# A change to a kernel

A Trainium2 kernel in Tile for eight cores. Each change is traced through the code before it is run; then its result is given, and at the end why.

## The inputs

From the reference program:

~~~python
kernel_name = 'mk_xattn_ffn_d1_seqx_r8_5ba744'
~~~

The reference program's inputs, by name, type and shape, before any split over the cores:

~~~text
x: bfloat16 [16, 256, 128]
ctx_768: bfloat16 [16, 1601, 96]
L0_xattn_Wq: bfloat16 [128, 1024]
L0_xattn_Wk: bfloat16 [96, 1024]
L0_xattn_Wv: bfloat16 [96, 1024]
L0_xattn_Wo: bfloat16 [1024, 128]
L0_xattn_bo: bfloat16 [128]
L0_ffn_router_weight: bfloat16 [32, 128]
L0_ffn_router_bias: bfloat16 [32]
L0_ffn_gate_w: bfloat16 [32, 64, 128]
L0_ffn_up_w: bfloat16 [32, 64, 128]
L0_ffn_down_w: bfloat16 [32, 128, 64]
L0_ffn_shared_gate_w: bfloat16 [128, 128]
L0_ffn_shared_up_w: bfloat16 [128, 128]
L0_ffn_shared_down_w: bfloat16 [128, 128]
~~~

## The kernel

This version passes the check below.

~~~python
from contextlib import ExitStack
from concourse import bass, mybir
from concourse.bass import MemoryType
from concourse.kernels.custom_comms.mesh import tile_mesh_allgather_device
F32 = mybir.dt.float32
F16 = mybir.dt.float16
BF16 = mybir.dt.bfloat16
ALU = mybir.AluOpType
ACTF = mybir.ActivationFunctionType
ENG = mybir.EngineType
PSUM = MemoryType.PSUM
NK = 1601
NT = 13
TAIL = NK - 12 * 128
SHIFT = 64.0
NV = 13
def input_shard_spec():
    s = ("core_a", "core_b", "hbm")
    return {"x": (s, None, None), "ctx_768": (s, None, None)}
class Background:
    def __init__(self):
        self.reset()
    def reset(self):
        self.step = 0
        self.queue = []
        self.pe = self.dve = self.act = 0
        self.credit = 140
        self.forced = False
        self.done = 0
    def add(self, name, gen, due):
        at = next((k for k, i in enumerate(self.queue) if i[3] > due), len(self.queue))
        self.queue.insert(at, [name, gen, self.step, due])
    def run_one(self, item):
        try:
            pe, dve, wait = next(item[1])
            item[2] = self.step + wait
            self.pe -= pe
            self.dve -= dve
        except StopIteration:
            self.queue.remove(item)
    def fill(self, pe, dve):
        self.pe = min(self.pe + pe, pe)
        self.dve = min(self.dve + dve, dve)
        self.act = min(self.act + self.credit, self.credit)
        while self.pe > 0 and self.dve > 0:
            item = next((i for i in self.queue if i[2] <= self.step), None)
            if item is None:
                return
            self.run_one(item)
    def finish(self, name=None):
        while True:
            last = next((i for i in self.queue if i[0] == name), None)
            if not self.queue or (name and last is None):
                return
            self.forced = True
            self.run_one(next(i for i in self.queue if i is last or not name or not i[0].startswith("post")))
            self.forced = False
def kernel(tc, ins, outs):
    nc = tc.nc
    out = outs[0]
    x_d, ctx_d = ins["x"], ins["ctx_768"]
    with ExitStack() as es:
        cp = es.enter_context(tc.tile_pool(name="const", bufs=1))
        wp = es.enter_context(tc.tile_pool(name="work", bufs=3))
        kp = es.enter_context(tc.tile_pool(name="kt", bufs=NV))
        pp = es.enter_context(tc.tile_pool(name="pt", bufs=4))
        dp = es.enter_context(tc.tile_pool(name="dr", bufs=1, space=MemoryType.DRAM))
        ps_s = es.enter_context(tc.tile_pool(name="ps_s", bufs=3, space=PSUM))
        ps_a = es.enter_context(tc.tile_pool(name="ps_a", bufs=2, space=PSUM))
        ps_m = es.enter_context(tc.tile_pool(name="ps_m", bufs=3, space=PSUM))
        es.enter_context(tc.manual_schedule(engines={ENG.PE, ENG.Activation, ENG.DVE, ENG.Pool}))
        vcopy, acopy = nc.vector.tensor_copy, nc.scalar.copy
        def mm_tile(shape, dt=F32):
            return ps_m.tile(shape, dt, tag="mm", name="mm")
        x_sb = cp.tile([128, 4, 128], BF16, name="x_sb")
        ctx_sb = cp.tile([128, 2, NT, 96], BF16, name="ctx_sb")
        wqT = cp.tile([128, 8, 128], BF16, name="wqT")
        wkT = cp.tile([128, 8, 96], BF16, name="wkT")
        wv_sb = cp.tile([96, 1024], BF16, name="wv_sb")
        wo_sb = cp.tile([128, 8, 128], BF16, name="wo_sb")
        bo_sb = cp.tile([128, 128], BF16, name="bo_sb")
        rb_sb = cp.tile([128, 32], BF16, name="rb_sb")
        rwT_sb = cp.tile([128, 1, 32], BF16, name="rwT_sb")
        gT = cp.tile([128, 17, 128], BF16, name="gT")
        uT = cp.tile([128, 17, 128], BF16, name="uT")
        dT = cp.tile([128, 17, 128], BF16, name="dT")
        d_sb = cp.tile([128, 17, 128], BF16, name="d_sb")
        ld = nc.sync.dma_start
        xv = [x_d[0, :, :].rearrange("(p j) h -> p j h", p=128), x_d[1, :, :].rearrange("(j p) h -> p j h", p=128)]
        cv = [ctx_d[b, 0:1536, :].rearrange("(p j) c -> p j c", p=128) for b in range(2)]
        ldt = nc.sync.dma_start_transpose
        ld(out=x_sb[:, 0:2, :], in_=xv[0])
        ld(out=ctx_sb[:, 0, 0:4, :], in_=cv[0][:, 0:4, :])
        ldt(out=wkT[:, 0:4, :], in_=ins["L0_xattn_Wk"][:, 0:512])
        ldt(out=wqT[:, 0:4, :], in_=ins["L0_xattn_Wq"][:, 0:512])
        ld(out=wv_sb[:], in_=ins["L0_xattn_Wv"][:, :])
        ld(out=ctx_sb[:, 0, 4:12, :], in_=cv[0][:, 4:12, :])
        ld(out=ctx_sb[0:TAIL, 0, 12, :], in_=ctx_d[0, 1536:NK, :])
        ldt(out=wkT[:, 4:8, :], in_=ins["L0_xattn_Wk"][:, 512:1024])
        ldt(out=wqT[:, 4:8, :], in_=ins["L0_xattn_Wq"][:, 512:1024])
        ld(out=x_sb[:, 2:4, :], in_=xv[1])
        ld(out=ctx_sb[:, 1, 0:12, :], in_=cv[1])
        ld(out=ctx_sb[0:TAIL, 1, 12, :], in_=ctx_d[1, 1536:NK, :])
        ldt(out=rwT_sb[:], in_=ins["L0_ffn_router_weight"][:, :])
        ld(out=bo_sb[:], in_=ins["L0_xattn_bo"][:].partition_broadcast(128))
        ld(out=rb_sb[:], in_=ins["L0_ffn_router_bias"][:].partition_broadcast(128))
        ld(out=wo_sb[:], in_=ins["L0_xattn_Wo"][:, :].rearrange("(c p) d -> p c d", p=128))
        ld(out=d_sb[:, 0:16, :].rearrange("p c (k i) -> p (c k) i", k=2),
           in_=ins["L0_ffn_down_w"][:, :, :].rearrange("e h i -> h e i"))
        ld(out=d_sb[:, 16, :], in_=ins["L0_ffn_shared_down_w"][:, :])
        for w, (routed, shared) in ((gT, ("gate_w", "shared_gate_w")), (uT, ("up_w", "shared_up_w"))):
            ldt(out=w[:, 0:16, :].rearrange("h c i -> h (c i)").unsqueeze(1),
                in_=ins["L0_ffn_" + routed][:, :, :].rearrange("e i h -> (e i) h"))
            ldt(out=w[:, 16:17, :], in_=ins["L0_ffn_" + shared][:, :])
        ldt(out=dT[:], in_=d_sb[:].rearrange("h c i -> h (c i)"))
        idb = cp.tile([128, 128], BF16, name="idb")
        idh = cp.tile([128, 128], F16, name="idh")
        idf = cp.tile([128, 128], F32, name="idf")
        warm = cp.tile([128, 512], BF16, name="warm")
        nc.vector.memset(warm[:], 0.0)
        nc.gpsimd.memset(idf[:], 0.0)
        nc.gpsimd.affine_select(out=idf[:], in_=idf[:], compare_op=ALU.not_equal, fill=1.0, base=0,
                                pattern=[[-1, 128]], channel_multiplier=1)
        nhalf = cp.tile([128, 4], F32, name="nhalf")
        nc.gpsimd.memset(nhalf[:], -0.5)
        vcopy(out=idb[:], in_=idf[:])
        vcopy(out=idh[:], in_=idf[:])
        def pe_warm(n, cols=512):
            w = ps_a.tile([128, 512], F32, name="acc", tag="acc")
            for _ in range(n):
                nc.tensor.matmul(w[:, 0:cols], warm[:, 0:128], warm[:, 0:cols], start=True, stop=True)
        pe_warm(6)
        def ln_stats(src, mv, t):
            st = wp.tile([128, 6], F32, name="st", tag="st")
            nc.vector.bn_stats(out=st[:], in_=src)
            nc.vector.bn_aggr(out=mv[:, t, :], in_=st[:])
        def ln_rstd(mv, rs, t0, t1):
            nc.vector.tensor_scalar(out=rs[:, t0:t1], in0=mv[:, t0:t1, 1], scalar1=1e-5, scalar2=None, op0=ALU.add)
            nc.gpsimd.tensor_tensor(out=rs[:, t0:t1], in0=rs[:, t0:t1], in1=nhalf[:, t0:t1], op=ALU.pow)
        def ln_apply(dst, src, mv, rs, t):
            nc.vector.tensor_scalar(out=dst, in0=src, scalar1=mv[:, t, 0:1], scalar2=rs[:, t:t + 1],
                                    op0=ALU.subtract, op1=ALU.mult)
        xn = cp.tile([128, 4, 128], F16, name="xn")
        xnT = cp.tile([128, 512], F16, name="xnT")
        mva = cp.tile([128, 4, 2], F32, name="mva")
        rsa = cp.tile([128, 4], F32, name="rsa")
        def ln1_stats(b):
            for t in (2 * b, 2 * b + 1):
                ln_stats(x_sb[:, t, :], mva, t)
            ln_rstd(mva, rsa, 2 * b, 2 * b + 2)
        def ln1_apply(b):
            for t in (2 * b, 2 * b + 1):
                ln_apply(xn[:, t, :], x_sb[:, t, :], mva, rsa, t)
        def ln1_tr(b, eng):
            pt = mm_tile([128, 256], F16)
            for i in range(2):
                nc.tensor.transpose(pt[:, i * 128:(i + 1) * 128], xn[:, 2 * b + i, :], idh[:])
            eng(out=xnT[:, b * 256:(b + 1) * 256], in_=pt[:])
        ctxT = cp.tile([97, 2, NK], BF16, name="ctxT")
        QP = cp.tile([97, 2, 16, 256], F16, name="QP")
        nc.gpsimd.memset(ctxT[96:97, 0, :], SHIFT)
        nc.gpsimd.memset(QP[96:97, 0, 0:2, :], 0.0)
        def ctx_transpose(b, j0, j1, eng):
            pt = mm_tile([96, 1024], BF16)
            for j in range(j0, j1):
                n = 128 if j < 12 else TAIL
                nc.tensor.transpose(pt[:, (j - j0) * 128:(j - j0) * 128 + n], ctx_sb[0:n, b, j, :],
                                    idb[0:n, 0:n])
            n = min(NK, j1 * 128) - j0 * 128
            eng(out=ctxT[0:96, b, j0 * 128:j0 * 128 + n], in_=pt[:, 0:n])
        Am = cp.tile([128, 16, 96], F16, name="Am")
        def a_mm(p0, p1, e1, e2):
            n = p1 - p0
            ms = [mm_tile([128, 4, 96]) for _ in range(2)]
            for p in range(p0, p1):
                for sd in range(2):
                    o = sd * 64
                    nc.tensor.matmul(ms[sd][:, p - p0, :], wqT[o:o + 64, p, :], wkT[o:o + 64, p, :],
                                     start=True, stop=True)
            av = Am[:].rearrange("c (p s) d -> c p s d", s=2)
            for sd, e in enumerate((e1, e2)):
                e(out=av[:, p0:p1, sd, :], in_=ms[sd][:, 0:n, :])
        def q_proj(b, p):
            if (b, p) == (0, 0):
                for i, eng in enumerate((acopy, vcopy)):
                    m = mm_tile([96, 256])
                    nc.tensor.matmul(m[:], Am[:, i, :], xnT[:, 0:256], start=True, stop=True)
                    eng(out=QP[0:96, b, i, :], in_=m[:])
            else:
                m = mm_tile([96, 2, 256])
                for i in range(2):
                    nc.tensor.matmul(m[:, i, :], Am[:, 2 * p + i, :], xnT[:, b * 256:(b + 1) * 256], start=True, stop=True)
                vcopy(out=QP[0:96, b, 2 * p:2 * p + 2, :], in_=m[:])
        VT = {}
        def v_alloc(b, p):
            VT[b, p] = kp.tile([128, NT, 2, 65], F16, name="vt", tag="vt")
            nc.gpsimd.memset(VT[b, p][:, :, :, 64:65], 1.0)
        def v_proj(b, p, c, eng=None):
            v = VT[b, p]
            j0, j1 = 4 * c, min(4 * c + 4, NT)
            n = 128 if c < 3 else TAIL
            m = mm_tile([128, 4, 2, 64])
            for j in range(j0, j1):
                nc.tensor.matmul(m[0:n, j - j0, :, :], ctxT[0:96, b, j * 128:j * 128 + n],
                                 wv_sb[:, p * 128:(p + 1) * 128], start=True, stop=True)
            (eng or vcopy)(out=v[0:n, j0:j1, :, 0:64], in_=m[0:n, 0:j1 - j0, :, :])
        ln1_stats(0)
        ctx_transpose(0, 0, 4, acopy)
        pe_warm(2)
        a_mm(0, 1, acopy, acopy)
        ln1_apply(0)
        ln1_tr(0, vcopy)
        v_alloc(0, 0)
        q_proj(0, 0)
        v_proj(0, 0, 0, acopy)
        pe_warm(2)
        sel = cp.tile([32, 2048], F16, name="sel")
        tiny = cp.tile([128, 32], F32, name="tiny")
        gs_t = [cp.tile([128, 8], F32, name="gs%d" % t) for t in range(4)]
        def late_consts():
            nc.gpsimd.memset(sel[:], 1.0)
            nc.gpsimd.affine_select(out=sel[:], in_=sel[:], compare_op=ALU.is_ge, fill=0.0, base=0,
                                    pattern=[[1, 2048]], channel_multiplier=-64)
            nc.gpsimd.affine_select(out=sel[:], in_=sel[:], compare_op=ALU.is_ge, fill=0.0, base=63,
                                    pattern=[[-1, 2048]], channel_multiplier=64)
            nc.gpsimd.memset(onesf[:], 1.0)
            nc.gpsimd.iota(tiny[:], pattern=[[-1, 32]], base=0, channel_multiplier=0,
                           allow_small_or_imprecise_dtypes=True)
            nc.gpsimd.tensor_scalar(out=tiny[:], in0=tiny[:], scalar1=1e-20, scalar2=0.0, op0=ALU.mult, op1=ALU.add)
            for t in range(4):
                nc.gpsimd.memset(gs_t[t][:], -3e38)
        rwT = cp.tile([128, 32], F32, name="rwT")
        xb = cp.tile([128, 4, 128], F32, name="xb")
        rbf = cp.tile([128, 32], F32, name="rbf")
        def small_prep():
            nc.gpsimd.tensor_scalar(out=rwT[:], in0=rwT_sb[:, 0, :], scalar1=0.5, scalar2=0.0, op0=ALU.mult, op1=ALU.add)
            for t in range(4):
                nc.gpsimd.tensor_tensor(out=xb[:, t, :], in0=x_sb[:, t, :], in1=bo_sb[:], op=ALU.add)
            nc.gpsimd.tensor_scalar(out=rbf[:], in0=rb_sb[:], scalar1=2.0, scalar2=1.0, op0=ALU.mult, op1=ALU.add)
        nc.gpsimd.memset(QP[96:97, 0, 2:16, :], 0.0)
        nc.gpsimd.memset(ctxT[96:97, 1, :], SHIFT)
        nc.gpsimd.memset(QP[96:97, 1, :, :], 0.0)
        bg = Background()
        def g_q(b, p):
            q_proj(b, p)
            yield 262, 598, 0
        def g_v(b, p):
            while bg.done < 8 * b + p - NV + 1:
                yield 0, 0, 1
            v_alloc(b, p)
            for c in range(4):
                v_proj(b, p, c)
                yield (264, 598, 0) if c < 3 else (66, 200, 0)
        def g_start():
            ctx_transpose(0, 4, 8, vcopy)
            yield 264, 600, 0
            v_proj(0, 0, 1)
            yield 264, 598, 0
            ctx_transpose(0, 8, 13, vcopy)
            yield 330, 700, 0
            v_proj(0, 0, 2)
            yield 264, 598, 0
            v_proj(0, 0, 3)
            yield 66, 200, 0
        def g_a(p0, p1):
            a_mm(p0, p1, vcopy, vcopy)
            yield 100 * (p1 - p0), 800, 0
        def g_b1():
            ln1_stats(1)
            yield 0, 700, 3
            ln1_apply(1)
            yield 0, 400, 1
            ln1_tr(1, vcopy)
            yield 131, 330, 0
            for j0, j1 in ((0, 4), (4, 8), (8, 12), (12, 13)):
                ctx_transpose(1, j0, j1, vcopy)
                yield 264, 598, 0
        def g_w():
            late_consts()
            small_prep()
            yield 0, 0, 8
            m = mm_tile([128, 32])
            nc.tensor.matmul(m[:], onesf[:], rwT[:], start=True, stop=True)
            nc.vector.scalar_tensor_tensor(out=rwT[:], in0=m[:], scalar=-1.0 / 128, in1=rwT[:], op0=ALU.mult, op1=ALU.add)
            yield 66, 100, 0
        OT = [cp.tile([128, 8, 128], F16, name="oT%d" % t) for t in range(4)]
        RL = cp.tile([128, 64], F32, name="RL")
        fin_a = cp.tile([128, 386], BF16, name="fin_a")
        fin_b = cp.tile([64, 256], BF16, name="fin_b")
        rl_used = [0]
        class Unit:
            def __init__(self, b, tiles, p):
                self.b, self.tiles, self.p = b, tiles, p
                self.nq = len(tiles)
                self.w = 128 * self.nq
                self.per = 2 // self.nq
                self.q0 = (tiles[0] % 2) * 128
                self.steps = [list(range(j, min(j + self.per, 12))) for j in range(0, 12, self.per)] + [[12]]
                self.acc = None
                self.sims, self.pts = {}, {}
            def rows(self, i):
                return 128 if self.steps[i][0] < 12 else TAIL
            def sim(self, i):
                if i == 0:
                    bg.finish("q%d_%d" % (self.b, self.p))
                s = ps_s.tile([128, self.per, 2, self.w], F32, name="s", tag="s")
                n = self.rows(i)
                for k, j in enumerate(self.steps[i]):
                    nc.tensor.matmul(s[0:n, k, :, :], ctxT[:, self.b, j * 128:j * 128 + n],
                                     QP[:, self.b, 2 * self.p:2 * self.p + 2, self.q0:self.q0 + self.w],
                                     start=True, stop=True)
                self.sims[i] = s
            def exp(self, i):
                n, nj = self.rows(i), len(self.steps[i])
                pt = pp.tile([128, self.per, 2, self.w], BF16, name="pt", tag="pt")
                nc.scalar.activation(out=pt[0:n, 0:nj, :, :], in_=self.sims.pop(i)[0:n, 0:nj, :, :], func=ACTF.Exp,
                                     scale=0.125)
                self.pts[i] = pt
            def av(self, i):
                if self.acc is None:
                    bg.finish("v%d_%d" % (self.b, self.p))
                    self.acc = ps_a.tile([128, 4, 128], F32, name="acc", tag="acc")
                n, pt = self.rows(i), self.pts.pop(i)
                for k, j in enumerate(self.steps[i]):
                    for h in range(2):
                        for t in range(self.nq):
                            nc.tensor.matmul(self.acc[:, h * self.nq + t, 0:65], pt[0:n, k, h, t * 128:t * 128 + 128],
                                             VT[self.b, self.p][0:n, j, h, :],
                                             start=(j == 0 and h == 0 and t == 0), stop=(j == 12),
                                             skip_group_check=True)
                if i == len(self.steps) - 1:
                    self.norm()
            def norm(self):
                bg.done += 1
                nq, ns = self.nq, 2 * self.nq
                rl = RL[:, rl_used[0]:rl_used[0] + ns]
                rl_used[0] += ns
                nc.vector.reciprocal(out=rl, in_=self.acc[:, 0:ns, 64])
                on = wp.tile([128, 2, 2, 64], F16, name="on", tag="on")
                nc.vector.tensor_tensor(
                    out=on[:, 0:nq, :, :].rearrange("q t h d -> q h t d"),
                    in0=self.acc[:, 0:ns, 0:64].rearrange("q (h t) d -> q h t d", t=nq),
                    in1=rl.rearrange("q (h t) -> q h t", t=nq).unsqueeze(3).to_broadcast([128, 2, nq, 64]),
                    op=ALU.mult)
                def g():
                    yield 0, 100, 3
                    tp = mm_tile([128, nq, 128], F16)
                    for i in range(nq):
                        nc.tensor.transpose(tp[:, i, :], on[:, i, :, :], idh[:])
                    for i, t in enumerate(self.tiles):
                        vcopy(out=OT[t][:, self.p, :], in_=tp[:, i, :])
                    yield 66 * nq, 200 * nq, 0
                bg.add("fin%d_%d" % (self.tiles[0], self.p), g(), -1)
        posts = {}
        def post_bufs(nt, key):
            n = nt * 128
            if key in posts:
                posts[key]["routed"] = 0
                return posts[key]
            posts[key] = dict(
                key=key, nt=nt, n=n, routed=0,
                x1=cp.tile([128, nt, 128], F32, name="x1" + key),
                xn2=cp.tile([128, nt, 128], F32, name="xn2" + key),
                xnTf=cp.tile([128, n], F32, name="xnTf" + key),
                xnTh=cp.tile([128, n], F16, name="xnTh" + key),
                wT=cp.tile([32, n], F16, name="wT" + key),
                hid=cp.tile([128, 17, n], F16, name="hid" + key),
                mv=cp.tile([128, 2, 2], F32, name="mv" + key),
                rs=cp.tile([128, 2], F32, name="rs" + key))
            if key != "t":
                posts[key]["wd"] = dp.tile([32, n], F16, name="wd" + key)
                posts[key]["wb"] = cp.tile([128, 16, n], F16, name="wb" + key)
            return posts[key]
        def wo_mm(y, t, c):
            nc.tensor.matmul(y, OT[t][:, c, :], wo_sb[:, c, :], start=(c == 0), stop=(c == 7))
        def x1_stats(B, i, t, y):
            nc.vector.tensor_tensor(out=B["x1"][:, i, :], in0=y, in1=xb[:, t, :], op=ALU.add)
            ln_stats(B["x1"][:, i, :], B["mv"], i)
        def x1_transpose(B):
            tp = mm_tile([128, 512])
            for i in range(B["nt"]):
                nc.tensor.transpose(tp[:, i * 128:(i + 1) * 128], B["xn2"][:, i, :], idf[:])
            return tp[:, 0:B["n"]]
        def g_wo(B, tiles):
            for i, t in enumerate(tiles):
                y = mm_tile([128, 128])
                for c in range(4):
                    wo_mm(y[:], t, c)
                yield 264, 0, 0
                for c in range(4, 8):
                    wo_mm(y[:], t, c)
                x1_stats(B, i, t, y[:])
                yield 264, 500, 0
            nt = len(tiles)
            ln_rstd(B["mv"], B["rs"], 0, nt)
            yield 0, 100, 3
            for i in range(nt):
                ln_apply(B["xn2"][:, i, :], B["x1"][:, i, :], B["mv"], B["rs"], i)
            yield 0, 200 * nt, 4
            tp = x1_transpose(B)
            vcopy(out=B["xnTh"][:], in_=tp)
            vcopy(out=B["xnTf"][:], in_=tp)
            yield 132 * nt, 400 * nt, 3
        def router_logits(B):
            lg = mm_tile([128, B["nt"], 32])
            for i in range(B["nt"]):
                nc.tensor.matmul(lg[:, i, :], B["xnTf"][:, i * 128:(i + 1) * 128], rwT[:], start=True, stop=True)
            return lg
        def router_tanh(B, lg, scale=1.0):
            th = wp.tile([128, B["nt"], 32], F32, name="rth", tag="rth")
            nc.scalar.activation(out=th[:], in_=lg[:], func=ACTF.Tanh, scale=scale)
            return th
        def router_pick(B, th, t, scale):
            nt = B["nt"]
            def tl(name, shape, dt=F32):
                return wp.tile([128] + shape, dt, name=name, tag=name)
            v = nc.vector
            sf = tl("sf", [nt, 32])
            v.tensor_tensor(out=sf[:], in0=th[:], in1=rbf[:].unsqueeze(1).to_broadcast([128, nt, 32]), op=ALU.add)
            yield
            m8 = tl("m8", [nt, 4, 8])
            for i in range(nt):
                for g in range(4):
                    v.max(out=m8[:, i, g, :], in_=sf[:, i, g * 8:(g + 1) * 8])
            yield
            g8 = tl("g8", [nt, 8])
            for i in range(nt):
                v.tensor_tensor(out=gs_t[t + i][:, 0:4], in0=m8[:, i, :, 0], in1=m8[:, i, :, 1], op=ALU.add)
            sc = tl("sc", [nt, 32])
            v.tensor_scalar(out=sc[:], in0=th[:], scalar1=1.0, scalar2=None, op0=ALU.add)
            yield
            for i in range(nt):
                v.max(out=g8[:, i, :], in_=gs_t[t + i][:])
            yield
            tm = tl("tm", [nt, 32])
            for i in range(nt):
                v.scalar_tensor_tensor(out=tm[:, i, :].rearrange("p (g e) -> p g e", g=4),
                                       in0=gs_t[t + i][:, 0:4].unsqueeze(2).to_broadcast([128, 4, 8]),
                                       scalar=g8[:, i, 1:2],
                                       in1=sf[:, i, :].rearrange("p (g e) -> p g e", g=4),
                                       op0=ALU.is_ge, op1=ALU.mult)
            yield
            v.tensor_tensor(out=tm[:], in0=tm[:], in1=tiny[:].unsqueeze(1).to_broadcast([128, nt, 32]), op=ALU.add)
            yield
            t8 = tl("t8", [nt, 8])
            for i in range(nt):
                v.max(out=t8[:, i, :], in_=tm[:, i, :])
            yield
            ws = tl("wsel", [nt, 32])
            sm = tl("sm", [nt])
            for i in range(nt):
                v.scalar_tensor_tensor(out=ws[:, i, :], in0=tm[:, i, :], scalar=t8[:, i, 3:4], in1=sc[:, i, :],
                                       op0=ALU.is_ge, op1=ALU.mult, accum_out=sm[:, i:i + 1])
            yield
            v.tensor_scalar(out=sm[:], in0=sm[:], scalar1=2e-20, scalar2=None, op0=ALU.add)
            yield
            v.reciprocal(out=sm[:], in_=sm[:])
            yield
            wh = tl("wh", [nt, 32], F16)
            for i in range(nt):
                v.tensor_scalar(out=wh[:, i, :], in0=ws[:, i, :], scalar1=sm[:, i:i + 1], scalar2=scale, op0=ALU.mult,
                                op1=ALU.mult)
            B["wh"] = wh
        def router_T(B, tp, eng):
            for i in range(B["nt"]):
                nc.tensor.transpose(tp[:, i * 128:(i + 1) * 128], B["wh"][:, i, :], idh[:])
            eng(out=B["wT"][:], in_=tp)
        def g_router(B, t):
            lg = router_logits(B)
            yield 100, 0, 1
            th = router_tanh(B, lg)
            yield 0, 0, 1
            for _ in router_pick(B, th, t, 1.25):
                yield 0, 150 * B["nt"], 1
            yield 0, 150, 3
            tp = mm_tile([32, 512], F16)
            router_T(B, tp[:, 0:B["n"]], vcopy)
            nc.sync.dma_start(out=B["wd"][:], in_=B["wT"][:])
            wv_ = B["wd"][:].rearrange("(c k) n -> k c n", k=2)
            for k in range(2):
                nc.sync.dma_start(out=B["wb"][k * 64:(k + 1) * 64, :, :], in_=wv_[k].partition_broadcast(64))
            B["routed"] = bg.step + 15
            yield 66 * B["nt"], 330, 0
        def chunk_gu(g, u, B, c):
            nc.tensor.matmul(g, gT[:, c, :], B["xnTh"][:], start=True, stop=True)
            nc.tensor.matmul(u, uT[:, c, :], B["xnTh"][:], start=True, stop=True)
        def g_chunk(B, cs):
            n, m = B["n"], len(cs)
            while bg.act < 0 and not bg.forced:
                yield 0, 0, 1
            bg.act -= 264
            gu = mm_tile([128, 2, m, n])
            for i, c in enumerate(cs):
                chunk_gu(gu[:, 0, i, :], gu[:, 1, i, :], B, c)
            yield n * m, 0, 2
            th = wp.tile([128, m, n], F32, name="th", tag="th")
            nc.scalar.activation(out=th[:], in_=gu[:, 0], func=ACTF.Tanh, scale=0.5)
            t1 = wp.tile([128, m, n], F32, name="t1", tag="t1")
            nc.vector.scalar_tensor_tensor(out=t1[:], in0=th[:], scalar=1.0, in1=gu[:, 0], op0=ALU.add, op1=ALU.mult)
            yield 0, m * n + 80, 0
            h = B["hid"][:, cs[0]:cs[0] + m, :]
            if cs == [16]:
                nc.vector.scalar_tensor_tensor(out=h, in0=t1[:], scalar=0.5, in1=gu[:, 1], op0=ALU.mult, op1=ALU.mult)
            else:
                nc.vector.tensor_tensor(out=h, in0=t1[:], in1=gu[:, 1], op=ALU.mult)
            yield 0, m * n + 80, 0
        def g_hid(B):
            while not B["routed"] or (B["routed"] > bg.step and not bg.forced):
                yield 0, 0, 1
            for c in range(0, 16, 4):
                nc.vector.tensor_tensor(out=B["hid"][:, c:c + 4, :], in0=B["hid"][:, c:c + 4, :],
                                        in1=B["wb"][:, c:c + 4, :], op=ALU.mult)
                yield 0, 2 * B["n"] + 66, 0
        def g_down(B, i, t):
            y = mm_tile([128, 128])
            for c in range(17):
                nc.tensor.matmul(y[:], B["hid"][:, c, i * 128:(i + 1) * 128], dT[:, c, :],
                                 start=(c == 0), stop=(c == 16))
                if c % 6 == 5:
                    yield 400, 0, 0
            nc.vector.tensor_tensor(out=fin_a[:, t * 128:(t + 1) * 128], in0=y[:], in1=B["x1"][:, i, :], op=ALU.add)
            yield 330, 200, 0
        def add_post(tiles, key, due):
            B = post_bufs(len(tiles), key)
            m = 256 // B["n"]
            todo = [[16]] + [list(range(c, c + m)) for c in range(0, 16, m)]
            busy = [0]
            def chunks(second):
                while todo:
                    while second and not bg.forced and any(i[0][0] == "v" for i in bg.queue):
                        yield 0, 0, 1
                    if todo:
                        busy[0] += 1
                        yield from g_chunk(B, todo.pop(0))
                        busy[0] -= 1
            def body():
                while busy[0] or todo:
                    yield 0, 0, 1
                yield from g_hid(B)
                for i, t in enumerate(tiles):
                    yield from g_down(B, i, t)
            def head():
                yield from g_wo(B, tiles)
                for second in (False, True):
                    bg.add("post" + key, chunks(second), due)
                bg.add("post" + key, body(), due)
                yield from g_router(B, tiles[0])
            bg.add("head" + key, head(), -1)
        onesf = cp.tile([128, 128], F32, name="onesf")
        def check_sums():
            cl = wp.tile([128, 64], F32, name="cl", tag="cl", bufs=1)
            bad = wp.tile([128, 1], F32, name="bad", tag="bad", bufs=1)
            nc.vector.tensor_scalar(out=cl[:], in0=RL[:], scalar1=1e-30, scalar2=1e20, op0=ALU.max, op1=ALU.min)
            nc.vector.scalar_tensor_tensor(out=cl[:], in0=cl[:], scalar=1.0, in1=RL[:], op0=ALU.mult,
                                           op1=ALU.not_equal, accum_out=bad[:])
            tot = ps_a.tile([128, 1], F32, name="acc", tag="acc")
            nc.tensor.matmul(tot[:], onesf[:], bad[:], start=True, stop=True)
            return tot
        def flag_sums(tot):
            nc.scalar.copy(out=fin_a[:, 384:386], in_=tot[:].to_broadcast([128, 2]))
        def tail_ffn(y, t):
            B = post_bufs(1, "t")
            x1 = B["x1"][:, 0, :]
            xh = wp.tile([128, 128], F16, name="xh", tag="xh", bufs=1)
            acopy(out=x1, in_=y)
            ln_stats(y, B["mv"], 0)
            ln_rstd(B["mv"], B["rs"], 0, 1)
            pe_warm(4, 256)
            tf = mm_tile([128, 128])
            nc.tensor.transpose(tf[:], x1, idf[:])
            acopy(out=B["xnTf"][:], in_=tf[:])
            pe_warm(3, 256)
            lg = router_logits(B)
            tot = check_sums()
            ln_apply(xh[:], x1, B["mv"], B["rs"], 0)
            th = router_tanh(B, lg, B["rs"][:, 0:1])
            flag_sums(tot)
            gather_a()
            pe_warm(5, 256)
            tp = mm_tile([128, 128], F16)
            nc.tensor.transpose(tp[:], xh[:], idh[:])
            vcopy(out=B["xnTh"][:], in_=tp[:])
            pick = router_pick(B, th, t, 2.5)
            G, W = {}, {}
            def gate(k):
                cs = [16] if k == 4 else list(range(4 * k, 4 * k + 4))
                m = len(cs)
                g = ps_s.tile([128, 4, 128], F32, name="s", tag="s")
                for i, c in enumerate(cs):
                    nc.tensor.matmul(g[:, i, :], gT[:, c, :], B["xnTh"][:], start=True, stop=True)
                sg = wp.tile([128, 4, 128], F16, name="sg", tag="sg", bufs=5)
                G[k] = [cs, sg, g[:, 1:2, :]]
                if k == 4:
                    up(k)
                nc.scalar.activation(out=sg[:, 0:m, :], in_=g[:, 0:m, :], func=ACTF.Silu)
            def up(k):
                if k != 4:
                    G[k][2] = ps_m.tile([128, 4, 128], F32, name="mm", tag="mm")[:]
                for i, c in enumerate(G[k][0]):
                    nc.tensor.matmul(G[k][2][:, i, :], uT[:, c, :], B["xnTh"][:], start=True, stop=True)
            def gu(k):
                gate(k)
                up(k)
            def ucopy(k):
                us = wp.tile([128, 4, 128], F16, name="us", tag="us", bufs=2)
                acopy(out=us[:], in_=G[k][2])
                G[k][2] = us[:]
            def t2(k):
                cs, sg, u = G[k]
                m = len(cs)
                nc.vector.tensor_tensor(out=B["hid"][:, cs[0]:cs[0] + m, :], in0=sg[:, 0:m, :], in1=u, op=ALU.mult)
            def wb(k):
                w = ps_s.tile([128, 4, 128], F32, name="s", tag="s")
                for i in range(4):
                    c = 4 * k + i
                    nc.tensor.matmul(w[:, i, :], sel[:, c * 128:(c + 1) * 128], B["wT"][:], start=True, stop=True)
                W[k] = wp.tile([128, 4, 128], F16, name="wbt", tag="wbt", bufs=4)
                acopy(out=W[k][:], in_=w[:])
            def hid(k, i0=0, i1=4):
                h = B["hid"][:, 4 * k + i0:4 * k + i1, :]
                nc.vector.tensor_tensor(out=h, in0=h, in1=W[k][:, i0:i1, :], op=ALU.mult)
            gate(4)
            gu(0)
            gu(1)
            ucopy(0)
            gu(2)
            ucopy(1)
            yd = ps_a.tile([64, 2, 128], F32, name="acc", tag="acc")
            for j in range(2):
                nc.tensor.matmul(yd[:, j, :], idf[:].rearrange("k (m j) -> k j m", j=2)[:, j, :], x1, start=(j == 0),
                                 stop=False, skip_group_check=True)
            gate(3)
            for _ in range(7):
                next(pick)
            t2(4)
            for _ in pick:
                pass
            tp = ps_a.tile([32, 512], F16, name="acc", tag="acc")
            router_T(B, tp[:, 0:128], vcopy)
            up(3)
            t2(0)
            def down(k):
                for c in G[k][0]:
                    h = B["hid"][:, c, :].rearrange("i (m j) -> i j m", j=2)
                    for j in range(2):
                        nc.tensor.matmul(yd[:, j, :], h[:, j, :], dT[:, c, :], start=False, stop=(c == 15),
                                         skip_group_check=True)
            wb(0)
            t2(1)
            wb(1)
            t2(2)
            hid(0)
            pe_warm(1)
            wb(2)
            down(4)
            wb(3)
            hid(1)
            t2(3)
            down(0)
            hid(2)
            hid(3, 0, 2)
            hid(3, 2, 4)
            down(1)
            down(2)
            down(3)
            acopy(out=fin_b[:], in_=yd[:].rearrange("m j h -> m (j h)"))
        every_a = cp.tile([128, 8, 386], BF16, name="every_a")
        every_b = cp.tile([64, 8, 256], BF16, name="every_b")
        ov = out[:, :, :].rearrange("(r b) (j p) h -> b j p r h", r=8, p=128, j=2)
        groups = [list(range(8))]
        def gather_a():
            tile_mesh_allgather_device(tc, every_a[:], fin_a[:], "R p f -> S p R f", replica_groups=groups)
            nc.sync.dma_start(out=out[:, :, :].rearrange("(r b) (p j) h -> b p r (j h)", r=8, p=128)[0],
                              in_=every_a[:, :, 0:256])
            nc.sync.dma_start(out=ov[1, 0], in_=every_a[:, :, 256:384])
        def gather_b():
            tile_mesh_allgather_device(tc, every_b[:], fin_b[:], "R p f -> S p R f", replica_groups=groups)
            nc.sync.dma_start(out=out[:, :, :].rearrange("(r b) (j m k) h -> b j m r (k h)", r=8, j=2, k=2)[1, 1],
                              in_=every_b[:])
        def true_max():
            zt = cp.tile([128, 97], F16, name="zt")
            nc.vector.memset(zt[:], 0.0)
            for b in range(2):
                for h in range(16):
                    for j in range(2):
                        mx = wp.tile([128, 4], F32, name="mx", tag="mx")
                        for c in range(4):
                            n = min(512, NK - 512 * c)
                            sc = ps_s.tile([128, 512], F32, name="s", tag="s")
                            nc.tensor.matmul(sc[:, 0:n], QP[0:96, b, h, j * 128:(j + 1) * 128],
                                             ctxT[0:96, b, c * 512:c * 512 + n], start=True, stop=True)
                            nc.vector.tensor_reduce(out=mx[:, c:c + 1], in_=sc[:, 0:n], op=ALU.max,
                                                    axis=mybir.AxisListType.X)
                        m1 = wp.tile([128, 1], F32, name="m1", tag="m1")
                        nc.vector.tensor_reduce(out=m1[:], in_=mx[:], op=ALU.max, axis=mybir.AxisListType.X)
                        nc.vector.tensor_scalar(out=zt[:, 96:97], in0=m1[:], scalar1=-1.0 / SHIFT, scalar2=None,
                                                op0=ALU.mult)
                        tp = mm_tile([97, 128], F16)
                        nc.tensor.transpose(tp[:], zt[:], idh[:])
                        vcopy(out=QP[96:97, b, h, j * 128:(j + 1) * 128], in_=tp[96:97, :])
        def run(guarded):
            units = [Unit(0, [0, 1], p) for p in range(8)] + [Unit(1, [2], p) for p in range(8)] + \
                    [Unit(1, [3], p) for p in range(8)]
            flat = [(u, i) for u in units for i in range(len(u.steps))]
            bg.reset()
            rl_used[0] = 0
            if guarded:
                true_max()
                bg.add("v0_0", g_v(0, 0), 1)
            else:
                bg.add("start", g_start(), 1)
                bg.add("a1", g_a(1, 4), 8)
                bg.add("a2", g_a(4, 8), 40)
                bg.add("b1", g_b1(), 70)
                bg.add("w", g_w(), 90)
                for p in range(8):
                    if p:
                        bg.add("q0_%d" % p, g_q(0, p), 13 * p - 3)
                    bg.add("q1_%d" % p, g_q(1, p), 102 + 7 * p - 3)
            for p in range(8):
                if p:
                    bg.add("v0_%d" % p, g_v(0, p), 13 * p - 3)
                bg.add("v1_%d" % p, g_v(1, p), 104 + 7 * p - 2)
            flat[0][0].sim(0)
            flat[1][0].sim(1)
            if not guarded:
                pe_warm(2)
            late = None
            for s, (u, i) in enumerate(flat):
                bg.step = s
                ui = units.index(u)
                if ui == 8 and i == 5:
                    bg.finish("fin0_7")
                    add_post([0, 1], "b0", 110)
                if ui == 16 and i == 5:
                    bg.finish("fin2_7")
                    add_post([2], "b1a", 170)
                u.exp(i)
                if s + 2 < len(flat):
                    flat[s + 2][0].sim(flat[s + 2][1])
                if late:
                    late[0].av(late[1])
                bg.fill(*((165, 440) if u.b == 0 else (300, 480 if ui < 12 else 650)))
                late = (u, i)
            bg.finish()
            v, k = late
            quick = wp.tile([128, 1], F32, name="quick", tag="quick", bufs=1)
            nc.scalar.activation(out=quick[:], in_=nhalf[:, 0:1], func=ACTF.Silu)
            v.av(k)
            yw = mm_tile([128, 128])
            nc.tensor.matmul(yw[:], idb[:], x_sb[:, 3, :], start=True, stop=False)
            nc.tensor.matmul(yw[:], idb[:], bo_sb[:], start=False, stop=False)
            for c in range(7):
                nc.tensor.matmul(yw[:], OT[3][:, c, :], wo_sb[:, c, :], start=False, stop=False)
            bg.finish()
            nc.tensor.matmul(yw[:], OT[3][:, 7, :], wo_sb[:, 7, :], start=False, stop=True)
            tail_ffn(yw[:], 3)
            gather_b()
        run(False)
        unsafe = cp.tile([1, 1], mybir.dt.int32, name="unsafe")
        nc.vector.tensor_reduce(out=unsafe[:], in_=every_a[0:1, :, 384], op=ALU.max, axis=mybir.AxisListType.X)
        rv = nc.values_load(unsafe[0:1, 0:1], min_val=0, max_val=1 << 20)
        with tc.If(rv > 0, preferred_fallthrough_block=False):
            run(True)
~~~

## The check

Each version is built for the chip and then run in the instruction-level simulator with its race detector on. The run must end, and the outputs must be finite and agree with the reference within bounds. A version can fail by a data race, a semaphore race, a deadlock, NaN or inf, wrong values, a read of memory that it has not written, or a refusal by the build. The simulator fills memory that was never written with NaN and refuses most reads of bytes that still belong to an earlier tile. Tile gives a tile its slot at its first write; tiles of one tag take their slots in the order in which the code first writes them, while other ready work may be reordered; a deadlock over slots is found when the kernel is built.

## Change 1, to the kernel above

~~~diff
--- before.py
+++ after.py
@@ -472,7 +472,7 @@
             yield 0, 0, 1
             for _ in router_pick(B, th, t, 1.25):
                 yield 0, 150 * B["nt"], 1
-            yield 0, 150, 3
+            yield 0, 150, 5
             tp = mm_tile([32, 512], F16)
             router_T(B, tp[:, 0:B["n"]], vcopy)
             nc.sync.dma_start(out=B["wd"][:], in_=B["wT"][:])
@@ -709,13 +709,13 @@
                 bg.add("v0_0", g_v(0, 0), 1)
             else:
                 bg.add("start", g_start(), 1)
-                bg.add("a1", g_a(1, 4), 8)
-                bg.add("a2", g_a(4, 8), 40)
+                bg.add("a1", g_a(1, 4), 6)
+                bg.add("a2", g_a(4, 8), 30)
                 bg.add("b1", g_b1(), 70)
                 bg.add("w", g_w(), 90)
                 for p in range(8):
                     if p:
-                        bg.add("q0_%d" % p, g_q(0, p), 13 * p - 3)
+                        bg.add("q0_%d" % p, g_q(0, p), 13 * p - 6)
                     bg.add("q1_%d" % p, g_q(1, p), 102 + 7 * p - 3)
             for p in range(8):
                 if p:
~~~

### Trace

1. The hunks, in order.
- `g_router`: the yield before the transpose goes from wait 3 to wait 5. It delays `tp` (tag "mm", 3 PSUM slots), `wT`, the DMAs to `wd` and `wb`, and `B["routed"]`.
- `run`: `a1` due 8 to 6 and `a2` due 40 to 30. These write `Am` through two "mm" tiles each.
- `run`: `q0_p` due from 13p-3 to 13p-6. These read `Am` and `xnT` and write `QP`.

2. Queue order. `add` inserts before the first item with a larger due.
- Old order: start 1, a1 8, q0_1 10, v0_1 10, q0_2 23, v0_2 23, q0_3 36, v0_3 36, a2 40, q0_4 49.
- New order: start 1, a1 6, q0_1 7, v0_1 10, q0_2 20, v0_2 23, a2 30, q0_3 33, v0_3 36, q0_4 46.
- Further on, q0_5 is 59, v0_5 62, b1 70, q0_6 72, v0_6 75, q0_7 85, v0_7 88, w 90, q1_0 102-3=99.

The one swap is a2 ahead of q0_3 and v0_3.

3. Could a `q_proj` read `Am` before it is written? `q_proj(0,p)` reads `Am[:, 2*p + i, :]`. q0_1 to q0_3 need entries 2 to 7, from `a_mm(1, 4)`. q0_4 to q0_7 need 8 to 15, from `a_mm(4, 8)`. `g_a` issues its whole body in the first `next`, and its `item[2]` is 0, so `fill` never skips it for a later item. a1 at 6 precedes q0_1 at 7, closer than before yet in order. a2 at 30 precedes q0_4 at 46. Forced runs take the queue front first, so `bg.finish("q0_1")` also runs a1 first. Closed by the dues.

4. Does `g_start` still come ahead of unit 0's needs? Fill is 165 PE, 440 DVE.
- Step 0 transposes 4..8, leaving PE -99, DVE -160. Step 1 has 66 and 280 and runs `v_proj(0, 0, 1)`.
- Step 3 transposes 8..13; step 5 runs `v_proj` chunk 2, step 6 chunk 3.
- `sim(4)` is issued at step 2, `sim(8)` at step 6, `av(4)` at step 5, `av(8)` at step 9. Each follows its producer.

a1 starts at step 7, after start ends, as the due of 8 would also give. Closed.

5. Does the earlier a2 delay q0_3 or v0_3 past their readers? Unit 3 starts at step 39, so its `sim(0)` is issued at step 37 and calls `bg.finish("q%d_%d" ...)`. `av` calls the same for v. A late item is forced before the read. a2 reads `wqT[:, 4:8]` and `wkT[:, 4:8]`, filled by early loads that wait on no compute; at worst PE stalls. Closed.

6. PSUM slots for a2: a [128,4,96] F32 tile is 1536 bytes, one bank, and two are taken with copies issued at once. No generator holds an "mm" tile across a yield that early, since `g_wo`, `lg`, `g_chunk` and `g_down` start from step 109. Three slots suffice.

7. Wait 5: is a tile held across it? `tp = mm_tile([32, 512], F16)` comes after the yield, and `lg` was last read by `router_tanh` before it. Only `wh` (SBUF, its own tag, 3 buffers) waits longer, and one head allocates it once. Closed.

8. Could the delay pile up four open "mm" tiles, so PE blocks on a slot whose reader sits behind an exp that needs PE? At `tp` the open ones are at most two chunk `gu` tiles. `tp` is the third, and its copy follows directly. `body` cannot open `y` while `busy[0] or todo`, so no chunk of the same post overlaps it. The b0 body may end about two steps later, roughly step 170. Post b1a is added at step 104+56+5=165, and its chunks are added only after `g_wo` has passed waits 3, 4 and 3, some ten steps on. Before that, b0's `y`, the `g_wo` tile and one momentary `fin` tile make three. These step numbers are estimates, but two steps do not use up the margin.

9. Does `g_hid` read `wb` before its DMA? `B["routed"] = bg.step + 15` is set after the DMAs are issued, and `while not B["routed"]` blocks even when forced. The data dependency on `wb` is a tracked tile access, so the spacing affects stalls alone. In the final `bg.finish()` the head, due -1, is at the front and runs before the body, so no endless yield arises. `wd` and `wT` keep their order.

10. The guarded run omits `a1`, `a2` and `q0`; it sees only the longer wait, under the same argument. No operand, shape or space changes.

11. Weighing: the riskiest access is `q_proj(0,1)` reading `Am`, now one due-step behind a1; `bg.add("a1", g_a(1, 4), 6)` against 13-6=7 closes it. A residual risk is slot overlap in the posts, estimated rather than counted exactly. Forecast: the version passes.

Verdict before the run: it passes the check (chance of passing: 92 in 100).

### Result

The version passed the check.

## Why change 1 passed

A near version read memory that it had not written, or went out of bounds:

~~~text
concourse.bass_interp.WorkerFailure: Worker process crashed during simulation: 1 (exit code 1), 2 (exit code 1), 3 (exit code 1), 4 (exit code 1), 5 (exit code 1), 6 (exit code 1), 7 (exit code 1), 8 (exit code 1)
Worker 1 raised RuntimeError: Attempt to read data for sbuf tensor Am_183 (id: 30) accessed memory that's uninitialized
(The other workers' errors are in this exception's `raised`, and on stderr.)
~~~

From that version to this one:

~~~diff
--- before.py
+++ after.py
@@ -710,5 +710,5 @@
             else:
                 bg.add("start", g_start(), 1)
-                bg.add("a1", g_a(1, 4), 8)
+                bg.add("a1", g_a(1, 4), 6)
                 bg.add("a2", g_a(4, 8), 30)
                 bg.add("b1", g_b1(), 70)
~~~

The place most easily broken is the queue position of `a1` against `q0_1`. `q_proj(0, 1)` reads `Am[:, 2 * p + i, :]`, entries 2 and 3, which only `a_mm(1, 4)` from `a1` writes. The earlier `a_mm(0, 1, acopy, acopy)` fills entries 0 and 1 alone.

`add` inserts before the first item with a larger due, and `fill` runs the first eligible item. For queued items that are not waiting, program order is therefore due order. In this version `bg.add("a1", g_a(1, 4), 6)` stands ahead of `q0_1` at 13 - 6 = 7.

In the near version `a1` stayed at 8 while `q0_1` had already moved to 7. Once `start` is exhausted, at step 7 by the printed credits, `q0_1` is first, so the matmul on `Am` is traced before any write of entries 2 and 3. Tile can order a read after a write only if the write was traced first. The message, "sbuf tensor Am_183 ... accessed memory that's uninitialized", names the tensor but prints no instruction. The reader follows from the code: only `q_proj` reads `Am`, and `q0_1` at 7 is the only item whose place against `a1` changes between dues 8 and 6.

`a2` at 30 against `q0_4` at 46 has a wide margin. The rule comes from the code's own queue and the message. The simulator pass settles nothing about the chip.

The trace in hindsight. Step 3 decided it, with the queue order of step 2: `a1` at 6 before `q0_1` at 7, entries 2 to 7 written by `a_mm(1, 4)`, and 8 to 15 by `a_mm(4, 8)` before `q0_4` at 46. The near run confirms that this order is the risk.

Recounted and right: the credits of step 4 (start ends at step 7), the start of unit 3 at step 39, the steps 109 and 165 at which the posts are added, and 1536 bytes per `a_mm` tile.

The aside of step 4, that a due of 8 would also start `a1` at step 7, holds only with the old `q0_1` at 10: with `q0_1` at 7 it puts `q0_1` first, as in the near version.

Step 8 rested on estimates, "roughly step 170" and "some ten steps on". The result settles that the longer wait causes no slot deadlock in this build; it does not confirm those step numbers.

To carry over. When due numbers in a hand-made work queue are changed, compare each consumer's new due with its producer's: here, for queued items that are not waiting, insertion order by due is program order, and a reader moved one place ahead of its writer reads unwritten memory.
